# Bottom MLP issued in a pipelined order with a double-buffered first hidden layer, with start-up weight loading rescheduled and scratch buffers re-placed

A Trainium2 kernel in raw Bass, reviewed for correctness before it was run.

## The reference

~~~python
import numpy as np
import jax
import jax.numpy as jnp
def _softmax(x, axis=-1):
    return jax.nn.softmax(x, axis=axis)
def _gelu(x):
    return jax.nn.gelu(x, approximate=True)
def _silu(x):
    return jax.nn.silu(x)
def _sigmoid(x):
    return jax.nn.sigmoid(x)
def _layernorm(x, axis=-1, eps=1e-05):
    m = jnp.mean(x, axis=axis, keepdims=True)
    v = jnp.var(x, axis=axis, keepdims=True)
    return (x - m) / jnp.sqrt(v + eps)
def _scatter_add(tgt, idx, src, axis=0):
    return tgt.at[idx].add(src)
def _segment_sum(src, seg, n):
    return jax.ops.segment_sum(src, seg, n)
kernel_name = 'mk_rec_standalone_d1_rec_r8_65707b'
def setup_inputs(seed: int=0):
    np.random.seed(seed)
    _w = jnp.asarray
    def _rec_inputs():
        import jax
        import jax.numpy as jnp
        _rk = jax.random.key(seed)
        r_numerical_input = -0.00338568 + 1.0005 * jax.random.normal(jax.random.fold_in(_rk, 1), (1024, 13), jnp.float32)
        r_categorical_inputs = jnp.stack([jax.random.randint(jax.random.fold_in(jax.random.fold_in(_rk, 2), 0), (1024,), 2, 12500, jnp.int32), jax.random.randint(jax.random.fold_in(jax.random.fold_in(_rk, 2), 1), (1024,), 1, 99999, jnp.int32), jax.random.randint(jax.random.fold_in(jax.random.fold_in(_rk, 2), 2), (1024,), 0, 12500, jnp.int32), jax.random.randint(jax.random.fold_in(jax.random.fold_in(_rk, 2), 3), (1024,), 5, 12500, jnp.int32), jax.random.randint(jax.random.fold_in(jax.random.fold_in(_rk, 2), 4), (1024,), 20, 99993, jnp.int32), jax.random.randint(jax.random.fold_in(jax.random.fold_in(_rk, 2), 5), (1024,), 0, 99993, jnp.int32), jax.random.randint(jax.random.fold_in(jax.random.fold_in(_rk, 2), 6), (1024,), 2, 99999, jnp.int32), jax.random.randint(jax.random.fold_in(jax.random.fold_in(_rk, 2), 7), (1024,), 2, 99995, jnp.int32), jax.random.randint(jax.random.fold_in(jax.random.fold_in(_rk, 2), 8), (1024,), 0, 99999, jnp.int32), jax.random.randint(jax.random.fold_in(jax.random.fold_in(_rk, 2), 9), (1024,), 2, 99986, jnp.int32), jax.random.randint(jax.random.fold_in(jax.random.fold_in(_rk, 2), 10), (1024,), 4, 99999, jnp.int32), jax.random.randint(jax.random.fold_in(jax.random.fold_in(_rk, 2), 11), (1024,), 15, 99999, jnp.int32), jax.random.randint(jax.random.fold_in(jax.random.fold_in(_rk, 2), 12), (1024,), 0, 99989, jnp.int32), jax.random.randint(jax.random.fold_in(jax.random.fold_in(_rk, 2), 13), (1024,), 5, 99990, jnp.int32), jax.random.randint(jax.random.fold_in(jax.random.fold_in(_rk, 2), 14), (1024,), 2, 99996, jnp.int32), jax.random.randint(jax.random.fold_in(jax.random.fold_in(_rk, 2), 15), (1024,), 3, 99994, jnp.int32), jax.random.randint(jax.random.fold_in(jax.random.fold_in(_rk, 2), 16), (1024,), 0, 99998, jnp.int32), jax.random.randint(jax.random.fold_in(jax.random.fold_in(_rk, 2), 17), (1024,), 13, 99998, jnp.int32), jax.random.randint(jax.random.fold_in(jax.random.fold_in(_rk, 2), 18), (1024,), 10, 12498, jnp.int32), jax.random.randint(jax.random.fold_in(jax.random.fold_in(_rk, 2), 19), (1024,), 0, 99999, jnp.int32), jax.random.randint(jax.random.fold_in(jax.random.fold_in(_rk, 2), 20), (1024,), 0, 99995, jnp.int32), jax.random.randint(jax.random.fold_in(jax.random.fold_in(_rk, 2), 21), (1024,), 1, 99998, jnp.int32), jax.random.randint(jax.random.fold_in(jax.random.fold_in(_rk, 2), 22), (1024,), 1, 99997, jnp.int32), jax.random.randint(jax.random.fold_in(jax.random.fold_in(_rk, 2), 23), (1024,), 2, 99989, jnp.int32), jax.random.randint(jax.random.fold_in(jax.random.fold_in(_rk, 2), 24), (1024,), 6, 12500, jnp.int32), jax.random.randint(jax.random.fold_in(jax.random.fold_in(_rk, 2), 25), (1024,), 2, 99995, jnp.int32)], axis=1)
        return (r_numerical_input, r_categorical_inputs)
    r_numerical_input, r_categorical_inputs = _rec_inputs()
    def _L0_rec_setup():
        import jax, jax.numpy as jnp
        import numpy as np
        B = 2048
        NUM_DENSE = 13
        NUM_TABLES = 26
        VOCAB = 12500
        D = 128
        BOT = [512, 256, 128]
        TOP = [1024, 1024, 512, 256, 1]
        TOP_IN = 27 * 26 // 2 + D + 1
        def _linear_params(key, fan_in, fan_out):
            kw, kb = jax.random.split(key)
            w = jax.random.normal(kw, (fan_out, fan_in), jnp.float32) * np.sqrt(2.0 / (fan_in + fan_out))
            b = jax.random.normal(kb, (fan_out,), jnp.float32) * np.sqrt(1.0 / fan_out)
            return (w, b)
        def _dlrm_forward(numerical_input, categorical_inputs, emb_tables, bot_params, top_params):
            x = numerical_input
            for w, b in bot_params:
                x = jax.nn.relu(x @ w.T + b)
            bottom = x
            emb = jax.vmap(lambda tbl, idx: tbl[idx])(emb_tables, categorical_inputs.T)
            concat = jnp.concatenate([bottom[:, None, :], jnp.transpose(emb, (1, 0, 2))], axis=1)
            inter = jnp.einsum('bnd,bmd->bnm', concat, concat)
            ti, tj = jnp.tril_indices(NUM_TABLES + 1, -1)
            inter_flat = inter[:, ti, tj]
            pad = jnp.zeros((numerical_input.shape[0], 1), dtype=bottom.dtype)
            y = jnp.concatenate([bottom, inter_flat, pad], axis=1)
            for w, b in top_params[:-1]:
                y = jax.nn.relu(y @ w.T + b)
            w, b = top_params[-1]
            return y @ w.T + b
        key = jax.random.key(seed)
        ks = jax.random.split(key, 16)
        numerical_input = jax.random.normal(ks[0], (B, NUM_DENSE), jnp.float32)
        categorical_inputs = jax.random.randint(ks[1], (B, NUM_TABLES), 0, VOCAB, jnp.int64 if jax.config.jax_enable_x64 else jnp.int32)
        bound = np.sqrt(1.0 / VOCAB)
        emb_tables = jax.random.uniform(ks[2], (NUM_TABLES, VOCAB, D), jnp.float32, -bound, bound)
        bw0, bb0 = _linear_params(ks[3], NUM_DENSE, BOT[0])
        bw1, bb1 = _linear_params(ks[4], BOT[0], BOT[1])
        bw2, bb2 = _linear_params(ks[5], BOT[1], BOT[2])
        tw0, tb0 = _linear_params(ks[6], TOP_IN, TOP[0])
        tw0 = tw0.at[:, -1].set(0.0)
        tw1, tb1 = _linear_params(ks[7], TOP[0], TOP[1])
        tw2, tb2 = _linear_params(ks[8], TOP[1], TOP[2])
        tw3, tb3 = _linear_params(ks[9], TOP[2], TOP[3])
        tw4, tb4 = _linear_params(ks[10], TOP[3], TOP[4])
        return dict(numerical_input=numerical_input, categorical_inputs=categorical_inputs, emb_tables=emb_tables, bw0=bw0, bb0=bb0, bw1=bw1, bb1=bb1, bw2=bw2, bb2=bb2, tw0=tw0, tb0=tb0, tw1=tw1, tb1=tb1, tw2=tw2, tb2=tb2, tw3=tw3, tb3=tb3, tw4=tw4, tb4=tb4)
    _L0_rec_all = _L0_rec_setup()
    _L0_rec_in = {k: v for k, v in _L0_rec_all.items() if k in ('emb_tables', 'bw0', 'bb0', 'bw1', 'bb1', 'bw2', 'bb2', 'tw0', 'tb0', 'tw1', 'tb1', 'tw2', 'tb2', 'tw3', 'tb3', 'tw4', 'tb4')}
    del _L0_rec_all
    return {'r_numerical_input': r_numerical_input, 'r_categorical_inputs': r_categorical_inputs, 'L0_rec_emb_tables': _L0_rec_in['emb_tables'], 'L0_rec_bw0': _L0_rec_in['bw0'], 'L0_rec_bb0': _L0_rec_in['bb0'], 'L0_rec_bw1': _L0_rec_in['bw1'], 'L0_rec_bb1': _L0_rec_in['bb1'], 'L0_rec_bw2': _L0_rec_in['bw2'], 'L0_rec_bb2': _L0_rec_in['bb2'], 'L0_rec_tw0': _L0_rec_in['tw0'], 'L0_rec_tb0': _L0_rec_in['tb0'], 'L0_rec_tw1': _L0_rec_in['tw1'], 'L0_rec_tb1': _L0_rec_in['tb1'], 'L0_rec_tw2': _L0_rec_in['tw2'], 'L0_rec_tb2': _L0_rec_in['tb2'], 'L0_rec_tw3': _L0_rec_in['tw3'], 'L0_rec_tb3': _L0_rec_in['tb3'], 'L0_rec_tw4': _L0_rec_in['tw4'], 'L0_rec_tb4': _L0_rec_in['tb4']}
def reference(r_numerical_input, r_categorical_inputs, L0_rec_emb_tables, L0_rec_bw0, L0_rec_bb0, L0_rec_bw1, L0_rec_bb1, L0_rec_bw2, L0_rec_bb2, L0_rec_tw0, L0_rec_tb0, L0_rec_tw1, L0_rec_tb1, L0_rec_tw2, L0_rec_tb2, L0_rec_tw3, L0_rec_tb3, L0_rec_tw4, L0_rec_tb4):
    import jax
    import jax.numpy as jnp
    def _L0_rec_ref(numerical_input, categorical_inputs, emb_tables, bw0, bb0, bw1, bb1, bw2, bb2, tw0, tb0, tw1, tb1, tw2, tb2, tw3, tb3, tw4, tb4):
        import jax, jax.numpy as jnp
        import numpy as np
        B = 2048
        NUM_DENSE = 13
        NUM_TABLES = 26
        VOCAB = 12500
        D = 128
        BOT = [512, 256, 128]
        TOP = [1024, 1024, 512, 256, 1]
        TOP_IN = 27 * 26 // 2 + D + 1
        def _linear_params(key, fan_in, fan_out):
            kw, kb = jax.random.split(key)
            w = jax.random.normal(kw, (fan_out, fan_in), jnp.float32) * np.sqrt(2.0 / (fan_in + fan_out))
            b = jax.random.normal(kb, (fan_out,), jnp.float32) * np.sqrt(1.0 / fan_out)
            return (w, b)
        def _dlrm_forward(numerical_input, categorical_inputs, emb_tables, bot_params, top_params):
            x = numerical_input
            for w, b in bot_params:
                x = jax.nn.relu(x @ w.T + b)
            bottom = x
            emb = jax.vmap(lambda tbl, idx: tbl[idx])(emb_tables, categorical_inputs.T)
            concat = jnp.concatenate([bottom[:, None, :], jnp.transpose(emb, (1, 0, 2))], axis=1)
            inter = jnp.einsum('bnd,bmd->bnm', concat, concat)
            ti, tj = jnp.tril_indices(NUM_TABLES + 1, -1)
            inter_flat = inter[:, ti, tj]
            pad = jnp.zeros((numerical_input.shape[0], 1), dtype=bottom.dtype)
            y = jnp.concatenate([bottom, inter_flat, pad], axis=1)
            for w, b in top_params[:-1]:
                y = jax.nn.relu(y @ w.T + b)
            w, b = top_params[-1]
            return y @ w.T + b
        bot = [(bw0, bb0), (bw1, bb1), (bw2, bb2)]
        top = [(tw0, tb0), (tw1, tb1), (tw2, tb2), (tw3, tb3), (tw4, tb4)]
        return _dlrm_forward(numerical_input, categorical_inputs, emb_tables, bot, top)
    y = _L0_rec_ref(r_numerical_input, r_categorical_inputs, L0_rec_emb_tables, L0_rec_bw0, L0_rec_bb0, L0_rec_bw1, L0_rec_bb1, L0_rec_bw2, L0_rec_bb2, L0_rec_tw0, L0_rec_tb0, L0_rec_tw1, L0_rec_tb1, L0_rec_tw2, L0_rec_tb2, L0_rec_tw3, L0_rec_tb3, L0_rec_tw4, L0_rec_tb4)
    return y
_drawn_inputs = setup_inputs
def setup_inputs(seed=0):
    import zlib
    import numpy as np
    out = dict(_drawn_inputs(seed))
    spreads = {}
    factors = {}
    for name, (base, spread) in spreads.items():
        noise = np.random.default_rng([zlib.crc32(name.encode()), seed]).standard_normal(out[name].shape)
        drawn = base * np.exp(spread * noise) if base else spread * noise
        out[name] = jnp.asarray(drawn.astype(out[name].dtype))
    for name, factor in factors.items():
        out[name] = (out[name] * factor).astype(out[name].dtype)
    return out
~~~

## The kernel before

This version passed the check below.

~~~python
from contextlib import ExitStack
import concourse.bass as bass
import concourse.mybir as mybir
F32 = mybir.dt.float32
F32R = mybir.dt.float32r
I32 = mybir.dt.int32
ALU = mybir.AluOpType
ACT = mybir.ActivationFunctionType
P = 128
B = 1024
TILES = B // P
GROUPS = TILES // 2
N = 2 * P
DENSE = 13
TABLES = 26
D = 128
BOT = (512, 256, 128)
TOP = (1024, 1024, 512, 256)
PAIRS = TABLES * (TABLES + 1) // 2
TOP_IN = D + PAIRS + 1
HALF = TABLES // 2
TURNS = (4, 3, 3, 3)
TURN0 = tuple(sum(TURNS[:q]) for q in range(4))
NT = 2 * len(TURNS)
SLOT = 32
QUAD = 4
QROWS = P // QUAD
SPANS = 4
SPAN = QROWS // SPANS
PER_BANK = 4
SMALL = 14
SMALL_HALF = SMALL // 2
def big_column(c, r):
    return 18 - r + 4 * c
def small_place():
    place = []
    for c in range(3):
        for r in range(4):
            j, at = 11 + r - 4 * c, 32 * r + big_column(c, r)
            place.append((j, c, at))
            if c == 2 and r < 2:
                place.append((2 - r, c, at + j))
    return place
SMALL_PLACE = small_place()
KCH = (4, 8, 8, 4)
STAGE = 1024
STAGES = 3
W_OFF = [sum(KCH[m] * TOP[m] for m in range(n)) for n in range(4)]
W_COLS = W_OFF[3] + KCH[3] * TOP[3]
LOADS = W_COLS // STAGE
BOT_BLOCKS = [(n, m) for n in range(3) for m in range(BOT[n] // P)]
TOP_BLOCKS = [(n, m) for n in range(4) for m in range(TOP[n] // P)]
HID = len(TOP_BLOCKS) - TOP[3] // P
NB = len(TOP_BLOCKS) + 1
BOT_PARTS = GROUPS
BOT_N = B // BOT_PARTS
BOT_NB = len(BOT_BLOCKS) * BOT_PARTS
PART0 = [0, 8, 16]
SOLOS = 2
WIDE = [min(512, o) for o in TOP]
WIDE_BLOCKS = [(n, m) for n in range(4) for m in range(TOP[n] // WIDE[n])]
NW = len(WIDE_BLOCKS)
WIDE0 = [sum(TOP[m] // WIDE[m] for m in range(n)) for n in range(4)]
NS = WIDE0[3]
def blocks_before(g):
    return BOT_NB + NB * (g - 1)
def parts_before(g):
    return HID * (g - 1)
def inputs_before(g):
    return 2 * SOLOS + 2 * (g - 1)
VECS = (4, 2, 1, 8, 8, 4, 2, 2)
V_BOT = (0, 4, 6)
V_TOP = (7, 15, 23, 27)
V_LAST = 29
def tile_units(d):
    return [("turn", d, c) for c in range(NT)] + [("dots", d, s) for s in range(SPANS)]
LEAD = 6
PACE = 26
def group_order(units):
    order = []
    units = list(units)
    now = due = 0
    for i, (n, _) in enumerate(TOP_BLOCKS):
        order.append(("block", i))
        now += 3 * KCH[n]
        if i == HID - 1:
            order.append(("split",))
        while units and now >= due:
            unit = units.pop(0)
            order.append(unit)
            if unit[0] == "turn":
                now += TURNS[unit[2] % 4]
                due += PACE
                if unit[2] == NT - 1:
                    due = now + 1
            else:
                now += 2 * SPAN
                due = now + 1 if unit[2] == 1 else now
    return order + units + [("last",)]
PAIR_UNITS = tile_units(0) + tile_units(1)
ORDER = group_order(PAIR_UNITS[LEAD:] + [("turn", 2, c) for c in range(LEAD)])
NEXT_LAST_ORDER = group_order(PAIR_UNITS[LEAD:])
LAST_ORDER = [("block", i) for i in range(len(TOP_BLOCKS))] + [("last",)]
LOADS_FIRST = 9
WEIGHT_UNITS = tuple(range(7)) + (10, 11) + tuple(range(12, 20))
SPLIT_UNIT = 52
def solo_steps(t):
    steps = [("solo_split", t)]
    for n in range(4):
        wides = [i for i, (layer, _) in enumerate(WIDE_BLOCKS) if layer == n]
        steps += [("wide", t, i) for i in wides] + [("flip", t, i) for i in wides]
    return steps + [("solo_last", t)]
def start_order():
    units = tile_units(0) + tile_units(1) + tile_units(2) + tile_units(3) + [("turn", 4, c) for c in range(LEAD)]
    steps = [("bottom", *divmod(b, len(BOT_BLOCKS))) for b in range(BOT_NB)] + solo_steps(0) + solo_steps(1)
    counts = ([5, 2, 5, 2, 5, 2, 5, 2] + [0, 0, 0, 0]
              + [0, 0, 0, 0, 0, 2, 2, 1] + [0, 0, 1, 0]
              + [0, 0, 1, 1, 2, 1, 1, 2] + [0, 0, 2, 0]
              + [1, 1, 1, 1, 0, 1, 1, 1] + [0, 0, 1, 0]
              + [2, 2] + [0] * (LEAD - 2))
    assert len(counts) == len(units) and sum(counts) == len(steps), (len(counts), len(units), sum(counts), len(steps))
    order, splits = [], iter(range(LOADS))
    for n, (count, unit) in enumerate(zip(counts, units)):
        order += steps[:count]
        steps = steps[count:]
        if n == SPLIT_UNIT:
            order.append(("split",))
        order.append(unit)
        if n in WEIGHT_UNITS:
            order.append(("weights", next(splits)))
    return order
START_ORDER = start_order()
def build(nc, xT, idx, tables, bw0, bw1, bw2, w0, w1, w2, w3, vecs, last_bias, out):
    with ExitStack() as ctx:
        def sb(name, shape, dt, stack=ctx):
            return stack.enter_context(nc.sbuf_tensor(name, shape, dt))
        def sem(name):
            return ctx.enter_context(nc.semaphore(name))
        w_hi = sb("w_hi", [P, W_COLS], F32R)
        w_lo = sb("w_lo", [P, W_COLS], F32R)
        bottom = sb("bottom", [P, B], F32)
        ident = sb("ident", [P, P], F32)
        vec = sb("vec", [P, sum(VECS)], F32)
        bias4 = sb("bias4", [P, 1], F32)
        rows_of = sb("rows_of", [P, TILES * TABLES], I32)
        rows_now = sb("rows_now", [P, 2, TABLES], I32)
        gathered = sb("gathered", [P, HALF, D], F32)
        vT = sb("vT", [P, QROWS, QUAD, SLOT], F32)
        pairs = sb("pairs", [P, 3, 2, P], F32)
        relu = sb("relu", [P, 2, N], F32)
        y = sb("y", [P, TILES], F32)
        dots_j = sb("dots_j", [32 + SMALL_HALF, SMALL_HALF, P], F32)
        with ExitStack() as first:
            hb0 = sb("hb0", [P, BOT[0] // P, BOT_N], F32, first)
            x_in = sb("x_in", [DENSE, B], F32, first)
            sb("place_of_stage", [P, STAGES, STAGE], F32, first)
            bw0_sb = sb("bw0_sb", [DENSE, BOT[0]], F32, first)
            bw1_sb = sb("bw1_sb", [P, BOT[0] // P, BOT[1]], F32, first)
            bw2_sb = sb("bw2_sb", [P, BOT[1] // P, BOT[2]], F32, first)
            hb1 = sb("hb1", [P, BOT[1] // P, BOT_N], F32, first)
            idx_raw = sb("idx_raw", [P, TILES * TABLES], I32, first)
            idx_wrap = sb("idx_wrap", [P, TILES * TABLES], I32, first)
        with ExitStack() as second:
            s_a = sb("s_a", [P, 8, 2, P], F32R, second)
            stage = sb("stage", [P, STAGES, STAGE], F32, second)
            s_b = sb("s_b", [P, 8, 2, P], F32R, second)
            wide = sb("wide", [P, 2, 512], F32, second)
        h_a = sb("h_a", [P, 8, 2, N], F32R)
        h_b = sb("h_b", [P, 8, 2, N], F32R)
        acc = ctx.enter_context(nc.psum_tensor("acc", [P, 2, 512], F32))
        turned = ctx.enter_context(nc.psum_tensor("turned", [P, 2, 512], F32))
        dots = ctx.enter_context(nc.psum_tensor("dots", [P, 2, 2, 512], F32))
        small_in = sem("small_in")
        idx_in = sem("idx_in")
        stage_in = [sem(f"stage_in{s}") for s in range(STAGES)]
        w_hi_done = sem("w_hi_done")
        w_lo_done = sem("w_lo_done")
        ident_zero = sem("ident_zero")
        ident_done = sem("ident_done")
        base_done = sem("base_done")
        idx_steps = sem("idx_steps")
        rows_copied = sem("rows_copied")
        rows_in = [sem(f"rows_in{q}") for q in range(len(TURNS))]
        part_free = sem("part_free")
        turn_done = sem("turn_done")
        vT_act = sem("vT_act")
        vT_dve = sem("vT_dve")
        vT_pads = sem("vT_pads")
        vT_bottom = sem("vT_bottom")
        span_done = sem("span_done")
        span_act = sem("span_act")
        span_dve = sem("span_dve")
        pairs_zero = sem("pairs_zero")
        pairs_in = sem("pairs_in")
        x_hi_done = sem("x_hi_done")
        x_lo_done = sem("x_lo_done")
        block_done = sem("block_done")
        block_read = sem("block_read")
        part_done = sem("part_done")
        wide_done = sem("wide_done")
        wide_copied = sem("wide_copied")
        flip_done = sem("flip_done")
        flip_hi = sem("flip_hi")
        flip_relu = sem("flip_relu")
        flip_lo = sem("flip_lo")
        solo_done = sem("solo_done")
        solo_y = sem("solo_y")
        y_out = sem("y_out")
        def w_part(w, n, k, m):
            at = W_OFF[n] + k * TOP[n] + m * P
            return w[:, at:at + P]
        def rows_of_group(g):
            return bass.ds(g * N, N)
        def layer_in(n):
            return (h_b, h_a, h_b, h_a)[n]
        def out_of(n):
            return (h_a, h_b, h_a)[n]
        def solo_in(n):
            return (s_b, s_a, s_b, s_a)[n]
        def solo_out(n):
            return (s_a, s_b, s_a)[n]
        def relu_chunks(chunks):
            return relu[:].rearrange("p s (c b) -> p (s c) b", b=P)[:, 0:chunks, :]
        block = ctx.enter_context(nc.Block())
        @block.sync
        def _(sp):
            sp.dma_start(idx_raw[:], idx).then_inc(idx_in, 16)
            sp.dma_start(x_in[:], xT).then_inc(small_in, 16)
            sp.dma_start(bw0_sb[:], bw0).then_inc(small_in, 16)
            sp.dma_start(vec[:], vecs).then_inc(small_in, 16)
            sp.dma_start(bw1_sb[:], bw1.rearrange("(k p) o -> p k o", p=P)).then_inc(small_in, 16)
            sp.dma_start(bw2_sb[:], bw2.rearrange("(k p) o -> p k o", p=P)).then_inc(small_in, 16)
            sp.dma_start(bias4[:], last_bias.to_broadcast([P, 1])).then_inc(small_in, 16)
            def load_weights(n):
                s = n % STAGES
                if n >= STAGES:
                    sp.wait_ge(w_lo_done, n - STAGES + 1)
                layer = max(m for m in range(4) if W_OFF[m] <= n * STAGE)
                src = (w0, w1, w2, w3)[layer]
                chunks = STAGE // TOP[layer]
                k = (n * STAGE - W_OFF[layer]) // TOP[layer]
                sp.dma_start(stage[:, s, :].rearrange("p (k o) -> p k o", k=chunks),
                             src[k * P:(k + chunks) * P, :].rearrange("(k p) o -> p k o", p=P)
                             ).then_inc(stage_in[s], 16)
            def move_pairs(t, d):
                sp.wait_ge(span_act, SPANS * (t + 1))
                sp.wait_ge(span_dve, SPANS * (t + 1))
                for j, c, at in SMALL_PLACE:
                    lower = j <= SMALL_HALF
                    sp.dma_start(pairs[at:at + j, c, d, :],
                                 dots_j[32 * lower:32 * lower + j, (j - 1) % SMALL_HALF, :]
                                 ).then_inc(pairs_in, 16)
            for n in range(LOADS_FIRST):
                load_weights(n)
            move_pairs(0, 0)
            for n in range(LOADS_FIRST, LOADS):
                load_weights(n)
            move_pairs(1, 1)
            with sp.Fori(1, GROUPS) as g:
                for d in range(2):
                    move_pairs(2 * g + d, d)
            sp.wait_ge(block_read, blocks_before(GROUPS))
            sp.dma_start(out.rearrange("(p t) o -> p (t o)", p=P), y[:]).then_inc(y_out, 16)
            sp.wait_ge(y_out, 16)
        @block.gpsimd
        def _(pool):
            nc.gpsimd.iota(rows_of[:], [[0, TILES], [tables.shape[0] // TABLES, TABLES]],
                           base=0, channel_multiplier=0).then_inc(base_done, 1)
            nc.gpsimd.memset(ident[:], 0.0).then_inc(ident_zero, 1)
            pool.wait_ge(ident_zero, 1)
            nc.gpsimd.affine_select(out=ident[:], in_=ident[:], compare_op=ALU.not_equal, fill=1.0, base=0,
                                    pattern=[[-1, P]], channel_multiplier=1).then_inc(ident_done, 1)
            def take_rows(t, d):
                nc.gpsimd.tensor_copy(rows_now[:, d, :], rows_of[:, bass.ds(t * TABLES, TABLES)]
                                      ).then_inc(rows_copied, 1)
            def gather(t, d, half, first_use=False):
                for q, n in enumerate(TURNS):
                    if not first_use:
                        pool.wait_ge(turn_done, NT * t + 4 * half + q - 3)
                        pool.sem_inc(part_free, 1)
                    for e in range(TURN0[q], TURN0[q] + n):
                        c = HALF * half + e
                        nc.gpsimd.indirect_dma_start(
                            gathered[:, e, :], None, tables,
                            bass.IndirectOffsetOnAxis(ap=rows_now[:, d, c:c + 1], axis=0)
                        ).then_inc(rows_in[q], 16)
            pool.wait_ge(idx_steps, 4)
            take_rows(0, 0)
            take_rows(1, 1)
            pool.wait_ge(rows_copied, 2)
            gather(0, 0, 0, first_use=True)
            gather(0, 0, 1)
            for half in range(2):
                gather(1, 1, half)
            with pool.Fori(1, TILES // 2) as k:
                for q, n in enumerate(TURNS):
                    pool.wait_ge(rows_in[q], 16 * n * 2 * 2 * k)
                for d in range(2):
                    take_rows(2 * k + d, d)
                pool.wait_ge(rows_copied, 2 * (k + 1))
                for d in range(2):
                    for half in range(2):
                        gather(2 * k + d, d, half)
        @block.tensor
        def _(pe):
            def bottom_block(h, i):
                n, m = BOT_BLOCKS[i]
                b = len(BOT_BLOCKS) * h + i
                if b >= 2:
                    pe.wait_ge(block_read, b - 1)
                b0 = b - m
                o = slice(m * P, (m + 1) * P)
                if n == 0:
                    terms = [(bw0_sb[:, o], x_in[:, h * BOT_N:(h + 1) * BOT_N])]
                elif n == 1:
                    terms = [(bw1_sb[:, k, o], hb0[:, k, :]) for k in range(BOT[0] // P)]
                else:
                    terms = [(bw2_sb[:, k, o], hb1[:, k, :]) for k in range(BOT[1] // P)]
                for k, (lhsT, rhs) in enumerate(terms):
                    if n > 0 and m == 0:
                        pe.wait_ge(block_read, b0 - len(terms) + k + 1)
                    last = nc.tensor.matmul(acc[:, b % 2, 0:BOT_N], lhsT, rhs, start=(k == 0), stop=(k == len(terms) - 1))
                last.then_inc(block_done, 1)
            def turn(t, c, first_use=False):
                q, half = c % 4, c // 4
                pe.wait_ge(rows_in[q], 16 * TURNS[q] * (2 * t + half + 1))
                if not first_use:
                    pe.wait_ge(vT_act if c % 2 else vT_dve, 4 * t + c // 2)
                for e in range(TURNS[q]):
                    last = nc.tensor.transpose(turned[:, c % 2, e * P:(e + 1) * P],
                                               gathered[:, TURN0[q] + e, :], ident[:])
                last.then_inc(turn_done, 1)
            def span(t, s, first_use=False):
                if s == 0:
                    pe.wait_ge(vT_act, 4 * (t + 1))
                    pe.wait_ge(vT_dve, 4 * (t + 1))
                    pe.wait_ge(vT_bottom, t + 1)
                if not first_use:
                    pe.wait_ge(span_act, SPANS * t + s - 1)
                    pe.wait_ge(span_dve, SPANS * t + s - 1)
                for e in range(SPAN):
                    a = SPAN * s + e
                    at = (e % PER_BANK) * QUAD * TABLES
                    last = nc.tensor.matmul(dots[:, s % 2, e // PER_BANK, at:at + QUAD * TABLES],
                                            vT[:, a].rearrange("p q n -> p (q n)"), vT[:, a, :, 1:TABLES + 1],
                                            start=True, stop=True)
                last.then_inc(span_done, 1)
            def top_block(g, i):
                n, m = TOP_BLOCKS[i]
                if isinstance(g, int) and g == 1 and i < 2:
                    pe.wait_ge(block_read, BOT_NB)
                    pe.wait_ge(solo_y, SOLOS)
                else:
                    pe.wait_ge(block_read, blocks_before(g) + i - 1)
                h = layer_in(n)
                for k in range(KCH[n]):
                    if m == 0 and n == 0 and k < 2:
                        pe.wait_ge(x_lo_done, inputs_before(g) + k + 1)
                    if m == 0 and n > 0:
                        pe.wait_ge(part_done, parts_before(g) + PART0[n - 1] + k + 1)
                    for f, (w, part) in enumerate(((w_hi, 0), (w_hi, 1), (w_lo, 0))):
                        last = nc.tensor.matmul(acc[:, i % 2, 0:N], w_part(w, n, k, m), h[:, k, part, 0:N],
                                                start=(k == 0 and f == 0), stop=(k == KCH[n] - 1 and f == 2))
                last.then_inc(block_done, 1)
            def last_layer(g):
                pe.wait_ge(block_read, blocks_before(g + 1) - 1)
                for d in range(2):
                    for k in range(TOP[3] // P):
                        last = nc.tensor.matmul(acc[:, 1, d:d + 1], relu[:, k, d * P:(d + 1) * P],
                                                vec[:, V_LAST + k:V_LAST + k + 1],
                                                start=(k == 0), stop=(k == TOP[3] // P - 1))
                last.then_inc(block_done, 1)
            def wide_block(t, i):
                n, m = WIDE_BLOCKS[i]
                if i >= 2:
                    pe.wait_ge(flip_relu, NW * t + i - 1)
                elif t == 0:
                    pe.wait_ge(block_read, BOT_NB)
                else:
                    pe.wait_ge(solo_y, t)
                h = solo_in(n)
                for k in range(KCH[n]):
                    if t == 0 and m == 0:
                        pe.wait_ge(w_lo_done, (W_OFF[n] + k * TOP[n]) // STAGE + 1)
                    if m == 0 and n == 0 and k < 2:
                        pe.wait_ge(x_lo_done, 2 * t + k + 1)
                    if m == 0 and n > 0 and k % 4 == 0:
                        pe.wait_ge(flip_lo, NS * t + WIDE0[n - 1] + k // 4 + 1)
                    at = W_OFF[n] + k * TOP[n] + m * WIDE[n]
                    for f, (part, w) in enumerate(((0, w_hi), (0, w_lo), (1, w_hi))):
                        last = nc.tensor.matmul(acc[:, i % 2, 0:WIDE[n]], h[:, k, part, :], w[:, at:at + WIDE[n]],
                                                start=(k == 0 and f == 0), stop=(k == KCH[n] - 1 and f == 2))
                last.then_inc(wide_done, 1)
            def flip(t, i):
                pe.wait_ge(wide_copied, NW * t + i + 1)
                for c in range(WIDE[WIDE_BLOCKS[i][0]] // P):
                    last = nc.tensor.transpose(acc[:, i % 2, c * P:(c + 1) * P], wide[:, i % 2, c * P:(c + 1) * P],
                                               ident[:])
                last.then_inc(flip_done, 1)
            def solo_last(t):
                pe.wait_ge(flip_relu, NW * (t + 1))
                for k in range(TOP[3] // P):
                    last = nc.tensor.matmul(acc[:, 0, 0:1], relu[:, 0, k * P:(k + 1) * P],
                                            vec[:, V_LAST + k:V_LAST + k + 1],
                                            start=(k == 0), stop=(k == TOP[3] // P - 1))
                last.then_inc(solo_done, 1)
            pe.wait_ge(small_in, 16 * 6)
            pe.wait_ge(ident_done, 1)
            pe.wait_ge(vT_pads, 1)
            for step in START_ORDER:
                if step[0] == "bottom":
                    bottom_block(*step[1:])
                if step[0] == "turn":
                    turn(step[1], step[2], first_use=(step[1] == 0 and step[2] < 2))
                if step[0] == "dots":
                    span(step[1], step[2], first_use=(step[1] == 0 and step[2] < 2))
                if step[0] == "wide":
                    wide_block(*step[1:])
                if step[0] == "flip":
                    flip(*step[1:])
                if step[0] == "solo_last":
                    solo_last(step[1])
            def run_group(order, g, t):
                for step in order:
                    if step[0] == "turn":
                        turn(t + step[1], step[2])
                    if step[0] == "dots":
                        span(t + step[1], step[2])
                    if step[0] == "block":
                        top_block(g, step[1])
                    if step[0] == "last":
                        last_layer(g)
            with pe.Fori(1, GROUPS - 2) as g:
                run_group(ORDER, g, 2 * g + 2)
            run_group(NEXT_LAST_ORDER, GROUPS - 2, TILES - 2)
            run_group(LAST_ORDER, GROUPS - 1, TILES)
        def copy_turn(engine_copy, t, c):
            q, half = c % 4, c // 4
            first_slot = 1 + HALF * half + TURN0[q]
            return engine_copy(vT[:, :, :, first_slot:first_slot + TURNS[q]].rearrange("p a q n -> p n q a"),
                               turned[:, c % 2, 0:TURNS[q] * P].rearrange("p (n q a) -> p n q a", q=QUAD, a=QROWS))
        def dots_of(g, rows, s, columns):
            return dots[32 * g:32 * g + rows, s % 2, :, 0:PER_BANK * QUAD * TABLES].rearrange(
                "p b (a q j) -> p b a q j", a=PER_BANK, q=QUAD)[:, :, :, g, columns]
        def copy_big(engine_copy, s, g, r, d):
            rows = big_column(2, r)
            b0 = g * QROWS + s * SPAN
            dst = pairs[32 * r:32 * r + rows, :, d, b0:b0 + SPAN].rearrange("p c (b a) -> p b a c", a=PER_BANK)
            return engine_copy(dst, dots_of(g, rows, s, slice(big_column(0, r) - 1, rows, 4)))
        def copy_small(engine_copy, s, g, lower):
            rows = SMALL_HALF if lower else SMALL
            b0 = g * QROWS + s * SPAN
            first = 0 if lower else SMALL_HALF
            dst = dots_j[32 * lower:32 * lower + rows, :, b0:b0 + SPAN].rearrange("p j (b a) -> p b a j", a=PER_BANK)
            return engine_copy(dst, dots_of(g, rows, s, slice(first, first + SMALL_HALF)))
        SPAN_ACT = (0, 1)
        SPAN_DVE = (2, 3)
        def copy_span(engine_copy, s, quadrants, d):
            for g in quadrants:
                for lower in (True, False):
                    copy_small(engine_copy, s, g, lower)
                for r in range(4):
                    last = copy_big(engine_copy, s, g, r, d)
            return last
        @block.scalar
        def _(act):
            def bottom_block(h, i):
                n, m = BOT_BLOCKS[i]
                b = len(BOT_BLOCKS) * h + i
                act.wait_ge(block_done, b + 1)
                dst = bottom[:, h * BOT_N:(h + 1) * BOT_N] if n == 2 else (hb0, hb1)[n][:, m, :]
                nc.scalar.activation(dst, acc[:, b % 2, 0:BOT_N], ACT.Relu,
                                     bias=vec[:, V_BOT[n] + m:V_BOT[n] + m + 1]).then_inc(block_read, 1)
            def turn(t, c):
                if c == NT - 1:
                    act.wait_ge(turn_done, NT * t + c + 1)
                    nc.scalar.copy(vT[:, :, :, 0].rearrange("p a q -> p q a"),
                                   bottom[:, bass.ds(t * P, P)].rearrange("p (q a) -> p q a", q=QUAD)
                                   ).then_inc(vT_bottom, 1)
                if c % 2:
                    act.wait_ge(turn_done, NT * t + c + 1)
                    copy_turn(nc.scalar.copy, t, c).then_inc(vT_act, 1)
            def span(t, s, d, first_use=False):
                if s == 0 and not first_use:
                    act.wait_ge(pairs_in, 16 * SMALL * t)
                    if isinstance(t, int) and t < 4:
                        if t >= 2:
                            act.wait_ge(x_lo_done, 2 * (t - 1))
                    else:
                        act.wait_ge(x_lo_done, t - d + 2 * SOLOS - 2)
                act.wait_ge(span_done, SPANS * t + s + 1)
                copy_span(nc.scalar.copy, s, SPAN_ACT, d).then_inc(span_act, 1)
            def split_input(g):
                nc.scalar.copy(h_b[:, 0, 0, 0:N], bottom[:, rows_of_group(g)]).then_inc(x_hi_done, 1)
                act.wait_ge(pairs_in, 16 * SMALL * 2 * (g + 1))
                act.wait_ge(span_dve, SPANS * 2 * (g + 1))
                nc.scalar.copy(h_b[:, 1:4, 0, 0:N], pairs[:].rearrange("p c d b -> p c (d b)")).then_inc(x_hi_done, 1)
            def top_block(g, i):
                n, m = TOP_BLOCKS[i]
                bias = vec[:, V_TOP[n] + m:V_TOP[n] + m + 1]
                act.wait_ge(block_done, blocks_before(g) + i + 1)
                if i < HID:
                    if i >= 2:
                        act.wait_ge(part_done, parts_before(g) + i - 1)
                    nc.scalar.activation(relu[:, i % 2, 0:N], acc[:, i % 2, 0:N], ACT.Relu, bias=bias)
                    nc.scalar.activation(out_of(n)[:, m, 0, 0:N], acc[:, i % 2, 0:N], ACT.Relu, bias=bias
                                         ).then_inc(block_read, 1)
                else:
                    act.wait_ge(part_done, parts_before(g) + min(i - 1, HID))
                    nc.scalar.activation(relu[:, i % 2, 0:N], acc[:, i % 2, 0:N], ACT.Relu, bias=bias
                                         ).then_inc(block_read, 1)
            def last_layer(g):
                act.wait_ge(block_done, blocks_before(g + 1))
                nc.scalar.activation(y[:, bass.ds(2 * g, 2)], acc[:, 1, 0:2], ACT.Identity,
                                     bias=bias4[:, 0:1]).then_inc(block_read, 1)
            def solo_split(t):
                nc.scalar.copy(s_b[:, 0, 0, :], bottom[:, t * P:(t + 1) * P]).then_inc(x_hi_done, 1)
                act.wait_ge(pairs_in, 16 * SMALL * (t + 1))
                act.wait_ge(span_dve, SPANS * (t + 1))
                nc.scalar.copy(s_b[:, 1:4, 0, :], pairs[:, :, t, :]).then_inc(x_hi_done, 1)
            def wide_block(t, i):
                act.wait_ge(wide_done, NW * t + i + 1)
                if NW * t + i >= 2:
                    act.wait_ge(flip_done, NW * t + i - 1)
                nc.scalar.copy(wide[:, i % 2, 0:WIDE[WIDE_BLOCKS[i][0]]],
                               acc[:, i % 2, 0:WIDE[WIDE_BLOCKS[i][0]]]).then_inc(wide_copied, 1)
            def flip(t, i):
                n, m = WIDE_BLOCKS[i]
                if i < NS:
                    chunks = WIDE[n] // P
                    act.wait_ge(flip_relu, NW * t + i + 1)
                    nc.scalar.copy(solo_out(n)[:, m * chunks:(m + 1) * chunks, 0, :], relu_chunks(chunks)
                                   ).then_inc(flip_hi, 1)
            def solo_last(t):
                act.wait_ge(solo_done, t + 1)
                nc.scalar.activation(y[:, t:t + 1], acc[:, 0, 0:1], ACT.Identity,
                                     bias=bias4[:, 0:1]).then_inc(solo_y, 1)
            act.wait_ge(small_in, 16 * 6)
            for step in START_ORDER:
                if step[0] == "bottom":
                    bottom_block(*step[1:])
                if step[0] == "turn":
                    if step[1:] == (0, NT - 1):
                        act.wait_ge(block_read, len(BOT_BLOCKS))
                    turn(*step[1:])
                if step[0] == "dots":
                    if step[1:] == (0, 0):
                        act.wait_ge(pairs_zero, 1)
                    span(step[1], step[2], step[1] % 2, first_use=(step[1] == 0))
                if step[0] == "solo_split":
                    if step[1] == 0:
                        act.wait_ge(block_read, BOT_NB)
                    solo_split(step[1])
                if step[0] == "wide":
                    wide_block(*step[1:])
                if step[0] == "flip":
                    flip(*step[1:])
                if step[0] == "solo_last":
                    solo_last(step[1])
                if step[0] == "split":
                    act.wait_ge(w_lo_done, LOADS)
                    split_input(1)
            def run_group(order, g, t):
                for step in order:
                    if step[0] == "turn":
                        turn(t + step[1], step[2])
                    if step[0] == "dots":
                        span(t + step[1], step[2], step[1])
                    if step[0] == "split":
                        split_input(g + 1)
                    if step[0] == "block":
                        top_block(g, step[1])
                    if step[0] == "last":
                        last_layer(g)
            with act.Fori(1, GROUPS - 2) as g:
                run_group(ORDER, g, 2 * g + 2)
            run_group(NEXT_LAST_ORDER, GROUPS - 2, TILES - 2)
            run_group(LAST_ORDER, GROUPS - 1, TILES)
        @block.vector
        def _(dve):
            def low_part(out_ap, whole, high, done):
                nc.vector.tensor_tensor(out_ap, whole, high.bitcast(F32), ALU.subtract).then_inc(done, 1)
            def split_weights(n):
                cols = slice(n * STAGE, (n + 1) * STAGE)
                dve.wait_ge(stage_in[n % STAGES], 16 * (n // STAGES + 1))
                nc.vector.tensor_copy(w_hi[:, cols], stage[:, n % STAGES, :]).then_inc(w_hi_done, 1)
                dve.wait_ge(w_hi_done, n + 1)
                low_part(w_lo[:, cols], stage[:, n % STAGES, :], w_hi[:, cols], w_lo_done)
            def turn(t, c):
                if c % 2 == 0:
                    dve.wait_ge(turn_done, NT * t + c + 1)
                    copy_turn(nc.vector.tensor_copy, t, c).then_inc(vT_dve, 1)
            def span(t, s, d, first_use=False):
                if s == 0 and not first_use:
                    dve.wait_ge(pairs_in, 16 * SMALL * t)
                    if isinstance(t, int) and t < 4:
                        if t >= 2:
                            dve.wait_ge(x_lo_done, 2 * (t - 1))
                    else:
                        dve.wait_ge(x_lo_done, t - d + 2 * SOLOS - 2)
                dve.wait_ge(span_done, SPANS * t + s + 1)
                copy_span(nc.vector.tensor_copy, s, SPAN_DVE, d).then_inc(span_dve, 1)
            def split_input(g):
                dve.wait_ge(x_hi_done, inputs_before(g) + 1)
                low_part(h_b[:, 0, 1, 0:N], bottom[:, rows_of_group(g)], h_b[:, 0, 0, 0:N], x_lo_done)
                dve.wait_ge(x_hi_done, inputs_before(g) + 2)
                low_part(h_b[:, 1:4, 1, 0:N], pairs[:].rearrange("p c d b -> p c (d b)"), h_b[:, 1:4, 0, 0:N], x_lo_done)
            def top_block(g, i):
                if i < HID:
                    n, m = TOP_BLOCKS[i]
                    h = out_of(n)
                    dve.wait_ge(block_read, blocks_before(g) + i + 1)
                    low_part(h[:, m, 1, 0:N], relu[:, i % 2, 0:N], h[:, m, 0, 0:N], part_done)
            def solo_split(t):
                dve.wait_ge(x_hi_done, 2 * t + 1)
                low_part(s_b[:, 0, 1, :], bottom[:, t * P:(t + 1) * P], s_b[:, 0, 0, :], x_lo_done)
                dve.wait_ge(x_hi_done, 2 * t + 2)
                low_part(s_b[:, 1:4, 1, :], pairs[:, :, t, :], s_b[:, 1:4, 0, :], x_lo_done)
            def flip(t, i):
                n, m = WIDE_BLOCKS[i]
                chunks = WIDE[n] // P
                k0 = m * chunks
                if i == 0 and t > 0:
                    dve.wait_ge(solo_done, t)
                if NS * t + i > 0:
                    dve.wait_ge(flip_lo, NS * t + min(i, NS))
                dve.wait_ge(flip_done, NW * t + i + 1)
                for c in range(chunks):
                    v = V_TOP[n] + k0 + c
                    last = nc.vector.tensor_scalar(relu_chunks(chunks)[:, c, :], acc[:, i % 2, c * P:(c + 1) * P],
                                                   vec[:, v:v + 1], 0.0, ALU.add, ALU.max)
                last.then_inc(flip_relu, 1)
                if i < NS:
                    dve.wait_ge(flip_hi, NS * t + i + 1)
                    low_part(solo_out(n)[:, k0:k0 + chunks, 1, :],
                             relu_chunks(chunks),
                             solo_out(n)[:, k0:k0 + chunks, 0, :], flip_lo)
            vocab = tables.shape[0] // TABLES
            dve.wait_ge(idx_in, 16)
            nc.vector.tensor_scalar(idx_wrap[:], idx_raw[:], 0, vocab, ALU.is_lt, ALU.mult).then_inc(idx_steps, 1)
            dve.wait_ge(idx_steps, 1)
            nc.vector.tensor_tensor(idx_wrap[:], idx_raw[:], idx_wrap[:], ALU.add).then_inc(idx_steps, 1)
            dve.wait_ge(idx_steps, 2)
            nc.vector.tensor_scalar(idx_raw[:], idx_wrap[:], 0, vocab - 1, ALU.max, ALU.min).then_inc(idx_steps, 1)
            dve.wait_ge(idx_steps, 3)
            dve.wait_ge(base_done, 1)
            nc.vector.tensor_tensor(rows_of[:], rows_of[:], idx_raw[:], ALU.add).then_inc(idx_steps, 1)
            nc.vector.memset(vT[:, :, :, TABLES + 1:SLOT], 0.0).then_inc(vT_pads, 1)
            nc.vector.memset(pairs[:], 0.0).then_inc(pairs_zero, 1)
            for step in START_ORDER:
                if step[0] == "weights":
                    split_weights(step[1])
                if step[0] == "turn":
                    turn(*step[1:])
                if step[0] == "dots":
                    if step[1:] == (0, 0):
                        dve.wait_ge(pairs_zero, 1)
                    span(step[1], step[2], step[1] % 2, first_use=(step[1] == 0))
                if step[0] == "solo_split":
                    solo_split(step[1])
                if step[0] == "flip":
                    flip(*step[1:])
                if step[0] == "split":
                    split_input(1)
            def run_group(order, g, t):
                for step in order:
                    if step[0] == "turn":
                        turn(t + step[1], step[2])
                    if step[0] == "dots":
                        span(t + step[1], step[2], step[1])
                    if step[0] == "split":
                        split_input(g + 1)
                    if step[0] == "block":
                        top_block(g, step[1])
            with dve.Fori(1, GROUPS - 2) as g:
                run_group(ORDER, g, 2 * g + 2)
            run_group(NEXT_LAST_ORDER, GROUPS - 2, TILES - 2)
            run_group(LAST_ORDER, GROUPS - 1, TILES)
def kernel(**inputs):
    import numpy as np
    import concourse.bacc as bacc
    from concourse.bass_utils import run_bass_kernel_spmd as run
    a = {k.removeprefix("L0_rec_"): np.asarray(v) for k, v in inputs.items()}
    def by_block(v):
        return v.reshape(-1, P).T
    xT = a["r_numerical_input"].reshape(P, TILES, DENSE).transpose(2, 1, 0).reshape(DENSE, B)
    idx = a["r_categorical_inputs"].reshape(P, TILES * TABLES)
    vecs = np.concatenate([by_block(a[k]) for k in ("bb0", "bb1", "bb2", "tb0", "tb1", "tb2", "tb3")]
                          + [by_block(a["tw4"].reshape(-1))], axis=1)
    pair = np.full((3, P), -1)
    for c in range(3):
        for r in range(4):
            j = big_column(c, r)
            pair[c, 32 * r:32 * r + j] = D + j * (j - 1) // 2 + np.arange(j)
    for j, c, at in SMALL_PLACE:
        pair[c, at:at + j] = D + j * (j - 1) // 2 + np.arange(j)
    pair[np.unravel_index(np.argmin(pair), pair.shape)] = TOP_IN - 1
    feature = np.concatenate([np.arange(D), pair.reshape(-1)])
    w0 = np.zeros((feature.size, TOP[0]), a["tw0"].dtype)
    w0[feature >= 0] = a["tw0"].T[feature[feature >= 0]]
    arrays = {
        "xT": xT, "idx": idx, "tables": a["emb_tables"].reshape(-1, D),
        "bw0": a["bw0"].T, "bw1": a["bw1"].T, "bw2": a["bw2"].T,
        "w0": w0, "w1": a["tw1"].T, "w2": a["tw2"].T, "w3": a["tw3"].T,
        "vecs": vecs, "last_bias": a["tb4"].reshape(1, 1),
    }
    arrays = {k: np.ascontiguousarray(v) for k, v in arrays.items()}
    nc = bacc.Bacc("TRN2", target_bir_lowering=False, num_devices=1)
    args = [nc.dram_tensor(k, v.shape, mybir.dt.from_np(v.dtype), kind="ExternalInput").ap()
            for k, v in arrays.items()]
    out = nc.dram_tensor("out", (B, 1), F32, kind="ExternalOutput").ap()
    build(nc, *args, out)
    return run(nc, [arrays], core_ids=[0]).results[0]["out"]
~~~

## The change

The bottom MLP ran one 256-column part at a time, so TensorE waited for ScalarE at each layer boundary. The change interleaves the first-layer blocks of part h+1 between the second- and third-layer blocks of part h, following one shared list, `BOT_ORDER`, with `hb0` doubled so both parts can be live. To make room, the index scratch moves under `relu` and `x_in` moves behind the stage placeholder. The start-up weight splits and `LOADS_FIRST` are retimed to suit the new order.

~~~diff
--- before.py
+++ after.py
@@ -54,8 +54,17 @@
 NB = len(TOP_BLOCKS) + 1
 BOT_PARTS = GROUPS
 BOT_N = B // BOT_PARTS
 BOT_NB = len(BOT_BLOCKS) * BOT_PARTS
+def bottom_order():
+    first = [[(h, 0, m) for m in range(BOT[0] // P)] for h in range(BOT_PARTS)] + [[]]
+    order = first[0]
+    for h in range(BOT_PARTS):
+        order = (order + [(h, 1, 0)] + first[h + 1][:2] + [(h, 1, 1)] + first[h + 1][2:] + [(h, 2, 0)])
+    return order
+BOT_ORDER = bottom_order()
+def bottom_read(h, n, m):
+    return BOT_ORDER.index((h, n, m)) + 1
 PART0 = [0, 8, 16]
 SOLOS = 2
 WIDE = [min(512, o) for o in TOP]
 WIDE_BLOCKS = [(n, m) for n in range(4) for m in range(TOP[n] // WIDE[n])]
@@ -100,10 +109,10 @@
 PAIR_UNITS = tile_units(0) + tile_units(1)
 ORDER = group_order(PAIR_UNITS[LEAD:] + [("turn", 2, c) for c in range(LEAD)])
 NEXT_LAST_ORDER = group_order(PAIR_UNITS[LEAD:])
 LAST_ORDER = [("block", i) for i in range(len(TOP_BLOCKS))] + [("last",)]
-LOADS_FIRST = 9
-WEIGHT_UNITS = tuple(range(7)) + (10, 11) + tuple(range(12, 20))
+LOADS_FIRST = 11
+WEIGHT_UNITS = tuple(range(8)) + (9, 11, 12) + tuple(range(17, 23))
 SPLIT_UNIT = 52
 def solo_steps(t):
     steps = [("solo_split", t)]
     for n in range(4):
@@ -111,10 +120,10 @@
         steps += [("wide", t, i) for i in wides] + [("flip", t, i) for i in wides]
     return steps + [("solo_last", t)]
 def start_order():
     units = tile_units(0) + tile_units(1) + tile_units(2) + tile_units(3) + [("turn", 4, c) for c in range(LEAD)]
-    steps = [("bottom", *divmod(b, len(BOT_BLOCKS))) for b in range(BOT_NB)] + solo_steps(0) + solo_steps(1)
-    counts = ([5, 2, 5, 2, 5, 2, 5, 2] + [0, 0, 0, 0]
+    steps = [("bottom", *which) for which in BOT_ORDER] + solo_steps(0) + solo_steps(1)
+    counts = ([7, 3, 3, 3, 3, 3, 3, 3] + [0, 0, 0, 0]
               + [0, 0, 0, 0, 0, 2, 2, 1] + [0, 0, 1, 0]
               + [0, 0, 1, 1, 2, 1, 1, 2] + [0, 0, 2, 0]
               + [1, 1, 1, 1, 0, 1, 1, 1] + [0, 0, 1, 0]
               + [2, 2] + [0] * (LEAD - 2))
@@ -146,21 +155,22 @@
         rows_now = sb("rows_now", [P, 2, TABLES], I32)
         gathered = sb("gathered", [P, HALF, D], F32)
         vT = sb("vT", [P, QROWS, QUAD, SLOT], F32)
         pairs = sb("pairs", [P, 3, 2, P], F32)
+        with ExitStack() as before_relu:
+            idx_raw = sb("idx_raw", [P, TILES * TABLES], I32, before_relu)
+            idx_wrap = sb("idx_wrap", [P, TILES * TABLES], I32, before_relu)
         relu = sb("relu", [P, 2, N], F32)
         y = sb("y", [P, TILES], F32)
         dots_j = sb("dots_j", [32 + SMALL_HALF, SMALL_HALF, P], F32)
         with ExitStack() as first:
-            hb0 = sb("hb0", [P, BOT[0] // P, BOT_N], F32, first)
+            hb0 = sb("hb0", [P, 2, BOT[0] // P, BOT_N], F32, first)
+            sb("place_of_stage", [P, STAGES, STAGE], F32, first)
             x_in = sb("x_in", [DENSE, B], F32, first)
-            sb("place_of_stage", [P, STAGES, STAGE], F32, first)
             bw0_sb = sb("bw0_sb", [DENSE, BOT[0]], F32, first)
             bw1_sb = sb("bw1_sb", [P, BOT[0] // P, BOT[1]], F32, first)
             bw2_sb = sb("bw2_sb", [P, BOT[1] // P, BOT[2]], F32, first)
             hb1 = sb("hb1", [P, BOT[1] // P, BOT_N], F32, first)
-            idx_raw = sb("idx_raw", [P, TILES * TABLES], I32, first)
-            idx_wrap = sb("idx_wrap", [P, TILES * TABLES], I32, first)
         with ExitStack() as second:
             s_a = sb("s_a", [P, 8, 2, P], F32R, second)
             stage = sb("stage", [P, STAGES, STAGE], F32, second)
             s_b = sb("s_b", [P, 8, 2, P], F32R, second)
@@ -302,24 +312,22 @@
                     for half in range(2):
                         gather(2 * k + d, d, half)
         @block.tensor
         def _(pe):
-            def bottom_block(h, i):
-                n, m = BOT_BLOCKS[i]
-                b = len(BOT_BLOCKS) * h + i
+            def bottom_block(h, n, m):
+                b = BOT_ORDER.index((h, n, m))
                 if b >= 2:
                     pe.wait_ge(block_read, b - 1)
-                b0 = b - m
                 o = slice(m * P, (m + 1) * P)
                 if n == 0:
                     terms = [(bw0_sb[:, o], x_in[:, h * BOT_N:(h + 1) * BOT_N])]
                 elif n == 1:
-                    terms = [(bw1_sb[:, k, o], hb0[:, k, :]) for k in range(BOT[0] // P)]
+                    terms = [(bw1_sb[:, k, o], hb0[:, h % 2, k, :]) for k in range(BOT[0] // P)]
                 else:
                     terms = [(bw2_sb[:, k, o], hb1[:, k, :]) for k in range(BOT[1] // P)]
                 for k, (lhsT, rhs) in enumerate(terms):
-                    if n > 0 and m == 0:
-                        pe.wait_ge(block_read, b0 - len(terms) + k + 1)
+                    if n > 0:
+                        pe.wait_ge(block_read, bottom_read(h, n - 1, k))
                     last = nc.tensor.matmul(acc[:, b % 2, 0:BOT_N], lhsT, rhs, start=(k == 0), stop=(k == len(terms) - 1))
                 last.then_inc(block_done, 1)
             def turn(t, c, first_use=False):
                 q, half = c % 4, c // 4
@@ -463,13 +471,17 @@
                     last = copy_big(engine_copy, s, g, r, d)
             return last
         @block.scalar
         def _(act):
-            def bottom_block(h, i):
-                n, m = BOT_BLOCKS[i]
-                b = len(BOT_BLOCKS) * h + i
+            def bottom_block(h, n, m):
+                b = BOT_ORDER.index((h, n, m))
                 act.wait_ge(block_done, b + 1)
-                dst = bottom[:, h * BOT_N:(h + 1) * BOT_N] if n == 2 else (hb0, hb1)[n][:, m, :]
+                if n == 0:
+                    dst = hb0[:, h % 2, m, :]
+                elif n == 1:
+                    dst = hb1[:, m, :]
+                else:
+                    dst = bottom[:, h * BOT_N:(h + 1) * BOT_N]
                 nc.scalar.activation(dst, acc[:, b % 2, 0:BOT_N], ACT.Relu,
                                      bias=vec[:, V_BOT[n] + m:V_BOT[n] + m + 1]).then_inc(block_read, 1)
             def turn(t, c):
                 if c == NT - 1:
@@ -539,10 +551,10 @@
             for step in START_ORDER:
                 if step[0] == "bottom":
                     bottom_block(*step[1:])
                 if step[0] == "turn":
-                    if step[1:] == (0, NT - 1):
-                        act.wait_ge(block_read, len(BOT_BLOCKS))
+                    if step[2] == NT - 1:
+                        act.wait_ge(block_read, bottom_read(step[1] * P // BOT_N, 2, 0))
                     turn(*step[1:])
                 if step[0] == "dots":
                     if step[1:] == (0, 0):
                         act.wait_ge(pairs_zero, 1)
~~~

## The check

The check is the build for the chip, then a run in the instruction-level simulator with its race detector on. The run must end, and the outputs must be finite and agree with the reference within bounds. The ways it can end:

A. it passes
B. a data race: two accesses to the same memory (SBUF, PSUM or DRAM) that nothing orders, a PSUM bank conflict among them
C. a semaphore race: a wait that different increments can meet, or an increment or clear that is not ordered with a wait and can change what the wait sees
D. deadlock or hang: instructions wait on each other for ever, whether the build finds the cycle, the simulator stops, or the run times out
E. NaN or inf turns up in an output or on the way
F. wrong values: finite, but they differ from the reference by more than the check allows
G. a read of memory that was never written or still holds another tile's data, or an access out of bounds
H. the build refuses the kernel: no space, an operand or instruction that the hardware rules do not allow, or a check of the builder such as low-precision accumulation
I. the chip stops the program with an error

## The review, before the run

**Block order and counts.** `bottom_order()` gives 28 entries: (0,0,0..3), (0,1,0), (1,0,0), (1,0,1), (0,1,1), (1,0,2), (1,0,3), (0,2,0), and so on, ending (3,1,0), (3,1,1), (3,2,0). This equals `BOT_NB`, so `blocks_before(g)` still holds. The new counts 7+3·7 also total 28, so the assert in `start_order` holds. PE and ACT both take `b` from `BOT_ORDER.index`, so they agree on the `acc` bank and on semaphore values.

**`acc` banks.** `pe.wait_ge(block_read, b - 1)` means block b-2 has been read before its bank is rewritten. ACT may still be reading b-1, which is in the other bank. The first wide block waits for `block_read >= BOT_NB`.

**`hb0` read after write.** Each n>0 matmul waits for `bottom_read(h, n - 1, k)`. For (1,1,0), index 11, these are 6, 7, 9 and 10. All come from earlier blocks, and only ACT increments `block_read`, in order.

**`hb0` write after read.** (2,0,0), index 12, overwrites half 0. ACT waits for `block_done >= 13`, while the last reader of half 0 is (0,1,1), index 7. Safe.

**`hb1`, single buffer.** (1,1,0), index 11, is written after `block_done >= 12`. Its previous reader is (0,2,0), index 10. The other parts repeat this pattern. The tail, 25 to 27, waits for 26 and 27 at (3,2,0), and neither wait is circular.

**`bottom` into `vT`.** ACT waits for `bottom_read(step[1] * P // BOT_N, 2, 0)`: 11 for tiles 0 and 1, 18 for tiles 2 and 3. All 28 blocks precede turn (0,7), so ACT never waits for an increment it has yet to issue. `solo_split(0)` still waits for `BOT_NB`.

**Address overlays.** In bytes from the shared base:
- `hb0` is 0–8192 and the placeholder 8192–20480, exactly where `stage` lands. Early weight DMAs touch nothing live.
- `x_in`, `bw0_sb`, `bw1_sb`, `bw2_sb` and `hb1` run from 20480 to 33792, under `s_b` and `wide`. Those are first written by ACT after `block_done` 28, or by DVE after `x_hi_done`.
- `s_a` covers `hb0` and is written later still.
- The last 1 KiB of `hb1` lies past `h_b`, over nothing.

**Index scratch under `relu`.** 1664 bytes fit within 2048. Its last user is the DVE add that raises `idx_steps` to 4. Pool waits for that before the gathers, whose completion leads through PE to `flip_done`, which DVE awaits before first writing `relu`. The input DMA is covered by `idx_in`.

**Weight ring.** `WEIGHT_UNITS` has 8+3+6 = 17 entries, equal to `LOADS`.
- Load 10 needs `w_lo_done >= 8`, met by the split after unit 7, so SP reaches `move_pairs(0, 0)`.
- Splits 8, 9 and 10, after units 9, 11 and 12, use loads already issued.
- Split 11, after unit 17, uses load 11, which follows `move_pairs(0, 0)`. That needs only the tile-0 spans, ending at unit 11.
- Load 16 needs 14, met after unit 19, ahead of its use at unit 22.
- PE's `wide(0,2)` sits before unit 22 and needs 12, met at unit 17. Layer 2 needs 16, met at unit 21. Layer 3 needs 17, met at unit 22.

No cycle. Each stage slot is reloaded only after its own low split, as before.

**Pairs and spans.** `span(1, 0)` waits for 16·14 on `pairs_in`, issued before load 11. `dots_j` stays guarded by the same waits.

**Numerics.** The same matmuls run over the same k order, so results do not change. The `hb0[:, h % 2, k, :]` slices are plain [128, 256] operands.

**Least trusted: SBUF space.** Persistent tensors take about 176.8 KB (decimal), led by 139,264 bytes for `w_hi` and `w_lo`. The peak rises from about 209.6 KB to 210.6 KB. The Trainium skill's SBUF page puts usable space near 208 KiB, or 212,992 bytes, which leaves about 2.3 KB for padding and builder constants.

Chances: A 91%, B 2%, C 1%, D 2%, E 0.5%, F 1%, G 0.5%, H 2%, I 0%.

Forecast: A.

## The result

The version passed the check.

## An earlier try

An earlier version of this change failed with a data race:

~~~text
RaceCondition: Single-core race (core 0)
WRITE(stage) without proper synchronization with prior op WRITE(x_in) that updates small_in to 16, but this WRITE only waited on small_in >= 0. Both are SDMA packets (numbered per (queue, engine) ring, over the whole run, in the order their producers registered them): prior is packets on HWDGE queue of SP (qSPDynamicHW) engines 0,1,2,3,4,5,6,7,8,9,10,11,12 (#1 on engine 0); current is packets on HWDGE queue of SP (qSPDynamicHW) engines 0,1,2,3,4,5,6,7,8,9,10,11,12,13,14,15 (#7 on engine 0): the two DMAs spray these bytes over their engines differently (or the simulator does not know which engi [cut]
Prior Instruction I-53 :  SP DMACopy out=[dt.float32@x_in_set:[[1024, 13], [1, 1024]]] in=[dt.float32@xT_set:[[1024, 13], [1, 1024]]] queue=qSPDynamicHW mode=Copy oob_is_err=True cce_op=AluOpType.bypass single_packet=False ant_dge_precooked=True  update:S[small_in]+=16
Current Instruction I-59 :  SP DMACopy out=[dt.float32@stage_set:[[3072, 128], [1, 1024]]] in=[dt.float32@w0_set:[[1024, 128], [1, 1024]]] queue=qSPDynamicHW mode=Copy oob_is_err=True cce_op=AluOpType.bypass single_packet=False ant_dge_precooked=True  update:S[stage_in0]+=16
~~~

From that version to this one:

~~~diff
--- before.py
+++ after.py
@@ -164,8 +164,8 @@
         dots_j = sb("dots_j", [32 + SMALL_HALF, SMALL_HALF, P], F32)
         with ExitStack() as first:
             hb0 = sb("hb0", [P, 2, BOT[0] // P, BOT_N], F32, first)
+            sb("place_of_stage", [P, STAGES, STAGE], F32, first)
             x_in = sb("x_in", [DENSE, B], F32, first)
-            sb("place_of_stage", [P, STAGES, STAGE], F32, first)
             bw0_sb = sb("bw0_sb", [DENSE, BOT[0]], F32, first)
             bw1_sb = sb("bw1_sb", [P, BOT[0] // P, BOT[1]], F32, first)
             bw2_sb = sb("bw2_sb", [P, BOT[1] // P, BOT[2]], F32, first)
~~~

## Which parts matter

Each of these was run through the same check:

- the change without its part at lines 316 to 321 (from `terms = [(bw1_sb[:, k, o], hb0[:, k, :]) for k in range(BOT[0] // P)]`) of the kernel before: was refused by the build ("IndexError: index 2 for dimension 1 is out of range [0, 2) for [128, 2, 4, 256]. Note bass does not support negative indexing. /   line 724, in kernel: build(nc, *args, out) /   line 314, in build: @block.tensor")

## Why

The version passed. The change rests on five things, and an earlier try speaks directly to only one of them.

**Overlay of the start-up buffers.** `stage` sits behind `s_a`, which is 8192 bytes, so it occupies bytes 8192 to 20480 from the shared base. Slot 0 is bytes 8192 to 12288. Loads 0 to 2 wait for nothing (`if n >= STAGES`), so these bytes must hold nothing live.
- Before the change, `hb0` (4096 bytes) and `x_in` (4096 bytes) together filled the space under `s_a`.
- The doubled `hb0` fills those 8192 bytes alone. With `place_of_stage` declared next, the placeholder coincides with `stage`, and `x_in` starts at 20480.
- In the earlier try `x_in` stood before the placeholder, at 8192 to 12288, which is slot 0 exactly. The detector reported `WRITE(stage)` against `WRITE(x_in)`, both from SP's queue. Swapping two declarations is the whole difference from that try to this version. The Trainium skill's DMA page says that DMAs on one queue are not ordered with each other, so issuing `x_in` first gave no protection.

**The buffers now at 20480 to 33792.** `x_in`, the bottom weights and `hb1` lie under `s_b` and `wide`, except the last 1 KiB of `hb1`, which lies past both. Before `solo_split(0)` writes `s_b`, ACT runs `act.wait_ge(block_read, BOT_NB)`, by which time TensorE has finished all 28 bottom blocks. `wide` is written only after `wide_done`.

**`hb0` and `hb1` across parts.** Part 1's first block, (1,0,0), has index 5, ahead of the reader (0,1,1) at index 7, so one copy of `hb0` would be overwritten too early. `hb0[:, h % 2, m, :]` keeps the two parts apart. Half 0 is written again by (2,0,0) at index 12, when ACT has waited for `block_done` 13. `hb1` needs no second copy: (1,1,0) at index 11 follows the reader (0,2,0) at index 10.

The read side is `pe.wait_ge(block_read, bottom_read(h, n - 1, k))`. Leaving out the TensorE part that holds this wait and the new `hb0` index was refused with an `IndexError`: the old subscript met the new dimension of size 2. That shows the index is needed. It says nothing about the wait, because the build stopped first. By count, the old wait formula gives thresholds at least as high in the new order, so it looks safe as well (not run).

**Weight ring.** Load 10, the last before `move_pairs(0, 0)`, needs `w_lo_done` 8, which the split after unit 7 supplies. By count there is slack up to `LOADS_FIRST = 14`. At 15, on SP, load 14 stands before `move_pairs(0, 0)` and needs `w_lo_done` 12. On VectorE, `solo_split(0)` stands before split 11, which would supply that value. SP would wait for VectorE, VectorE for ACT's `x_hi_done`, and ACT for the `pairs_in` that SP has not yet issued (not run).

**Index scratch under `relu`.** Its 1664 bytes fit within 2048. The last reader raises `idx_steps` to 4. Pool waits for that before the gathers, and through PE they precede the `flip_done` that VectorE awaits before writing `relu`.

The ring, the scratch move and the ACT wait for `bottom` were not tested one by one. No timing is shown.

## On a chip

The pass does not show that the new order is faster on a chip, since no timing is shown. It also leaves open chip timing of the kind that the Trainium skill's DMA page describes, where DMAs finish out of issue order; the code answers this with full-count semaphore waits, and no chip run is shown.

## The review in hindsight

The forecast was right. The deciding step was to lay the overlays out in bytes: "`hb0` is 0–8192 and the placeholder 8192–20480, exactly where `stage` lands. Early weight DMAs touch nothing live." That is the property the earlier try lacked, and the same sum applied to its declaration order puts `x_in` on slot 0.

The block indices also held up. Placing (2,0,0) at 12 against (0,1,1) at 7, and (1,1,0) at 11 against (0,2,0) at 10, settles both buffer reuses. On the ring, splits 8 to 11 were checked against the loads already issued, and the last load against the splits it waits for.

One matter of weighting: the review named SBUF space as the place deserving least trust. Its sum of about 210.6 KB against 212,992 bytes was sound, and the build accepted it. The failure that the earlier try did show lay in the hand-made overlay, which the review had closed correctly but listed as one check among others.

## What to carry to other kernels

When a buffer grows in a region that is overlaid by hand, recompute the byte range of every later tensor in both views, and check that each placeholder still covers the tensor it stands for. Two DMAs into the same bytes are not ordered by sharing a queue; have the engine that issues the second wait for the first's full semaphore count, or for work whose engine has itself waited for that count (as SP waits for `w_lo_done` here), and also for every reader of the first's data. When a loop is reordered into a pipeline, list the new issue order with indices and compare each buffer's last reader with its next writer.
